# A change to a kernel

A Trainium2 kernel in Tile. Each change is traced through the code before it is run; then its result is given, and at the end why.

## The inputs

From the reference program:

~~~python
kernel_name = 'mk_adj_resnorm_d2_adj_512_871908'
def setup_inputs(seed: int = 0):
    np.random.seed(seed)
    _w = jnp.asarray
    def _rec_inputs():
        import jax
        import jax.numpy as jnp
        _gk = jax.random.key(seed)
        x = -0.001547 + 1.001 * jax.random.normal(jax.random.fold_in(_gk, 1), (128, 128, 512), jnp.float32)
        _a = jax.random.bernoulli(jax.random.fold_in(_gk, 2), 0.0625, (128, 128))
        _a = jnp.logical_or(_a, jnp.swapaxes(_a, -1, -2))
        _a = jnp.logical_or(_a, jnp.eye(128, dtype=bool))
        _af = _a.astype(jnp.float32)
        _af = _af * jax.random.uniform(jax.random.fold_in(_gk, 3), (128, 128), jnp.float32, 0.05, 0.237401)
        adj = _af
        return x, adj
    x, adj = _rec_inputs()
    def _L0_gnn_setup():
        import jax, jax.numpy as jnp
        import numpy as np
        key = jax.random.key(seed)
        k1, k2, k3, k4 = jax.random.split(key, 4)
        B, D, N = (4, 128, 512)
        scale = 1.0 / np.sqrt(2 * D)
        x = jax.random.normal(k1, (B, D, N), dtype=jnp.float32)
        W1 = jax.random.normal(k2, (D, D), dtype=jnp.float32) * scale
        W2 = jax.random.normal(k3, (D, D), dtype=jnp.float32) * scale
        b = jax.random.normal(k4, (D,), dtype=jnp.float32) * scale
        return {'x': x, 'W1': W1, 'W2': W2, 'b': b}
    _L0_gnn_all = _L0_gnn_setup()
    _L0_gnn_in = {k: v for k, v in _L0_gnn_all.items() if k in ('b', )}
    del _L0_gnn_all
    def _L1_gnn_setup():
        import jax, jax.numpy as jnp
        import numpy as np
        B, N, D, H = (16, 1025, 512, 8)
        LN_EPS = 1e-05
        def _make_mask(key, n):
            n_proto = n - 1
            adj = jax.random.bernoulli(key, 0.03, (n_proto, n_proto)).astype(jnp.float32)
            adj = jnp.clip(adj + adj.T + jnp.eye(n_proto, dtype=jnp.float32), 0.0, 1.0)
            mask = jnp.zeros((n, n), dtype=jnp.float32)
            mask = mask.at[0, :].set(1.0).at[:, 0].set(1.0)
            mask = mask.at[1:, 1:].set(adj)
            return mask
        key = jax.random.key(seed)
        ks = jax.random.split(key, 7)
        s = 1.0 / np.sqrt(D)
        return {'x': jax.random.normal(ks[0], (B, N, D), dtype=jnp.float32), 'w_qkv': jax.random.uniform(ks[1], (D, 3 * D), dtype=jnp.float32, minval=-s, maxval=s), 'w_proj': jax.random.uniform(ks[2], (D, D), dtype=jnp.float32, minval=-s, maxval=s), 'b_proj': jnp.zeros((D,), dtype=jnp.float32), 'ln_gamma': jnp.ones((D,), dtype=jnp.float32), 'ln_beta': jnp.zeros((D,), dtype=jnp.float32), 'attn_mask': _make_mask(ks[3], N)}
    _L1_gnn_all = _L1_gnn_setup()
    _L1_gnn_in = {k: v for k, v in _L1_gnn_all.items() if k in ('w_qkv', 'w_proj', 'b_proj', 'ln_gamma', 'ln_beta', )}
    del _L1_gnn_all
    return {
        "x": x,
        "adj": adj,
        "L0_gnn_b": _L0_gnn_in["b"],
        "L1_gnn_w_qkv": _L1_gnn_in["w_qkv"],
        "L1_gnn_w_proj": _L1_gnn_in["w_proj"],
        "L1_gnn_b_proj": _L1_gnn_in["b_proj"],
        "L1_gnn_ln_gamma": _L1_gnn_in["ln_gamma"],
        "L1_gnn_ln_beta": _L1_gnn_in["ln_beta"],
    }
~~~

## The kernel

This version passes the check below.

~~~python
from contextlib import ExitStack
import concourse.bass as bass
import concourse.tile as tile
from concourse import mybir
from concourse.masks import make_identity
from concourse._compat import with_exitstack
FP = mybir.dt.float32
AF = mybir.ActivationFunctionType
ALU = mybir.AluOpType
AX = mybir.AxisListType
H = 8
EPS = 1e-5
MASKED = -1e30
ORDER = ("p1", "p7", "p5", "p6", "p2", "p4", "p3")
B11, T1, B21, B22, T2, T3, T4, KEPT = range(8)
B12 = {"q": T1, "k": T1, "v": T1, "o": KEPT}
RIGHT = {"p1": B11, "p2": B21, "p3": B22, "p4": T4, "p5": T1, "p6": T2, "p7": T3}
BANK = {"p1": "a", "p2": "a", "p7": "c", "p4": "c", "p5": "d", "p3": "d", "p6": "b"}
@with_exitstack
def tile_adj_resnorm_d2(
    ctx: ExitStack,
    tc: tile.TileContext,
    x: bass.AP,
    adj: bass.AP,
    b0: bass.AP,
    w_qkv: bass.AP,
    w_proj: bass.AP,
    b_proj: bass.AP,
    ln_gamma: bass.AP,
    ln_beta: bass.AP,
    out: bass.AP,
):
    nc = tc.nc
    B, T, D = x.shape
    P = 128
    G = 4
    assert T == P and D == 512 and B % G == 0
    NG = B // G
    KC = D // P
    HD = D // H
    HP = H // 2
    scale = HD ** -0.5
    HT = 2 * P
    const = ctx.enter_context(tc.tile_pool(name="const", bufs=1))
    xpool = ctx.enter_context(tc.tile_pool(name="xpool", bufs=17))
    half = ctx.enter_context(tc.tile_pool(name="half", bufs=3))
    work = ctx.enter_context(tc.tile_pool(name="work", bufs=1))
    small = ctx.enter_context(tc.tile_pool(name="small", bufs=6))
    ps_b = ctx.enter_context(tc.tile_pool(name="ps_b", bufs=1, space=bass.MemoryType.PSUM))
    ps_2 = ctx.enter_context(tc.tile_pool(name="ps_2", bufs=1, space=bass.MemoryType.PSUM))
    ps_1 = ctx.enter_context(tc.tile_pool(name="ps_1", bufs=2, space=bass.MemoryType.PSUM))
    xt = {}
    def load_x(b):
        xt[b] = xpool.tile([P, D], FP, tag="xt", name=f"xt_{b}")
        nc.sync.dma_start(xt[b], x[b])
    adj_sb = const.tile([P, P], FP, name="adj_sb")
    b0_sb = const.tile([P, 1], FP, name="b0_sb")
    ident = const.tile([P, P], FP, name="ident")
    make_identity(nc, ident)
    mhalf = const.tile([P, 1], FP, name="mhalf")
    nc.vector.memset(mhalf, -0.5)
    W = {}
    def load_w(name, src):
        w = const.tile([P, 8 if name == "o" else 7, 2, HT], FP, name=f"w_{name}")
        W[name] = w
        s = src.rearrange("(h c p) (d f) -> h p d c f", p=P, c=2, d=2)
        for h in range(2):
            for d in range(2):
                nc.sync.dma_start(w[:, B12[name] if (h, d) == (0, 1) else 2 * h + d], s[h, :, d])
    def weight_sums(name, engines, first=0):
        w, b12 = W[name], B12[name]
        todo = [(T3, B22, b12), (T1, b12, B11), (T2, B22, T1), (T4, B21, T2)]
        for e, (o, i0, i1) in zip(engines, todo[first:]):
            e.tensor_tensor(w[:, o], w[:, i0], w[:, i1], op=ALU.subtract)
    def load_row(vec, name):
        t = const.tile([P, D], FP, name=name)
        nc.sync.dma_start(t, bass.AP(tensor=vec.tensor, offset=vec.offset, ap=[[0, P], [1, D]]))
        return t
    wsrc = {n: w_qkv[:, i * D : (i + 1) * D] for i, n in enumerate(("q", "k", "v"))}
    wsrc["o"] = w_proj
    nc.sync.dma_start(adj_sb, adj)
    load_x(0)
    load_x(1)
    nc.sync.dma_start(b0_sb, b0.rearrange("(p o) -> p o", o=1))
    for b in range(2, G + 2):
        load_x(b)
    load_w("q", wsrc["q"])
    load_w("k", wsrc["k"])
    beta_sb = load_row(ln_beta, "beta_sb")
    load_w("v", wsrc["v"])
    load_x(G + 2)
    load_x(G + 3)
    load_w("o", wsrc["o"])
    bproj_sb = load_row(b_proj, "bproj_sb")
    gamma_sb = load_row(ln_gamma, "gamma_sb")
    adjT_ps = ps_1.tile([P, P], FP, tag="ps1", name="adjT_ps")
    nc.tensor.transpose(adjT_ps, adj_sb, ident)
    adjT = const.tile([P, P], FP, name="adjT")
    nc.scalar.copy(adjT, adjT_ps)
    mask = const.tile([P, P], FP, name="mask")
    mask_b = mask[:, None, :].to_broadcast([P, H, P])
    def stats(src, name):
        st = small.tile([P, 6], FP, tag="bnst", name=f"st_{name}")
        nc.vector.bn_stats(st, src)
        mv = small.tile([P, 2], FP, tag="mv", name=f"mv_{name}", bufs=8)
        nc.vector.bn_aggr(mv, st)
        return mv
    def rstd_of(mv, name):
        r = small.tile([P, 1], FP, tag="rstd", name=f"rstd_{name}", bufs=8)
        nc.gpsimd.tensor_scalar(r, mv[:, 1:2], EPS, None, op0=ALU.add)
        nc.gpsimd.tensor_tensor(r, r, mhalf, op=ALU.pow)
        return r
    norm0 = {}
    pa0 = {}
    def layer0_conv(b, ps=None):
        pa0[b] = ps_1.tile([P, D], FP, tag="ps1", name=f"pa_{b}") if ps is None else ps
        nc.tensor.matmul(pa0[b], adjT, xt[b], start=True, stop=True)
    def layer0_stats(b):
        mv = stats(xt[b], f"0_{b}")
        norm0[b] = mv, rstd_of(mv, f"0_{b}")
    def layer0_shift(b, eng=None):
        eng = eng or nc.gpsimd
        mv, rstd = norm0[b]
        r = small.tile([P, 1], FP, tag="r", name=f"r_{b}")
        nc.vector.tensor_reduce(r, pa0.pop(b), AX.X, ALU.max)
        eng.tensor_scalar(r, r, b0_sb, 0.0, op0=ALU.add, op1=ALU.max)
        m = small.tile([P, 1], FP, tag="m", name=f"m_{b}")
        eng.tensor_tensor(m, mv[:, 0:1], r, op=ALU.add)
        sh = small.tile([P, 1], FP, tag="sh", name=f"sh_{b}")
        eng.tensor_scalar(sh, r, m, rstd, op0=ALU.subtract, op1=ALU.mult)
        norm0[b] = rstd, sh
    def layer0_norm(b):
        rstd, sh = norm0.pop(b)
        nc.scalar.activation(xt[b], xt[b], AF.Identity, bias=sh, scale=rstd)
    xT = {}
    def transpose_x(b):
        h, j = b // 2, b % 2
        if h not in xT:
            xT[h] = half.tile([P, KC, HT], FP, tag="xT", name=f"xT_{h}")
        pt = ps_1.tile([P, KC, P], FP, tag="ps1", name=f"ptx_{b}")
        for c in range(KC):
            nc.tensor.transpose(pt[:, c, :], xt[b][:, c * P : (c + 1) * P], ident)
        nc.scalar.copy(xT[h][:, :, j * P : (j + 1) * P], pt)
    def add_beta(b):
        nc.gpsimd.tensor_tensor(xt[b], xt[b], beta_sb, op=ALU.add)
    lefts = {}
    def left_blocks(key, h0, h1):
        lefts[key] = {"p1": h0[:, 0:2, :], "p2": h0[:, 2:4, :], "a21": h1[:, 0:2, :], "p4": h1[:, 2:4, :]}
    def left_sums(key):
        s = lefts[key]
        def make(p, tag, i0, i1, op, bufs=1):
            s[p] = work.tile([P, 2, HT], FP, tag=tag, name=f"{tag}_{key[0]}{key[1]}", bufs=bufs)
            nc.vector.tensor_tensor(s[p], s[i0], s[i1], op=op)
        make("p7", "s3", "p1", "a21", ALU.subtract)
        make("p5", "s1", "a21", "p4", ALU.add)
        make("p6", "s2", "p5", "p1", ALU.subtract)
        make("p3", "s4", "p2", "p6", ALU.subtract, bufs=2)
    class Block:
        def __init__(self, name, w, left, transposed, dst):
            self.name, self.w, self.left, self.transposed = name, W[w], left, transposed
            self.dst = dst
            self.bank, self.t = {}, {}
        def tmp(self, n):
            self.t[n] = work.tile([P, 2, HT], FP, tag=f"b{n}", name=f"b{n}_{self.name}")
            return self.t[n]
        def multiply(self, p):
            bank, first = BANK[p], BANK[p] not in self.bank
            if first:
                self.bank[bank] = ps_b.tile([P, 2, HT], FP, tag=f"bank_{bank}", name=f"ps{bank}_{self.name}")
            ps, a, w = self.bank[bank], self.left[p], self.w[:, RIGHT[p]]
            for c in range(2):
                cs = slice(c * P, (c + 1) * P)
                for kc in range(2):
                    lhsT, rhs = (w[:, kc, cs], a[:, kc, :]) if self.transposed else (a[:, kc, cs], w[:, kc, :])
                    nc.tensor.matmul(
                        ps[:, c, :], lhsT, rhs, start=(first and c == 0 and kc == 0),
                        stop=(c == 1 and kc == 1), skip_group_check=True,
                    )
        def step(self, p):
            self.multiply(p)
            bank, t = self.bank, self.t
            add = lambda o, i0, i1: nc.vector.tensor_tensor(o, i0, i1, op=ALU.add)
            if p == "p1":
                nc.scalar.copy(self.tmp("t1"), bank["a"])
            elif p == "p7":
                nc.scalar.copy(self.tmp("t7"), bank["c"])
            elif p == "p5":
                add(self.tmp("t57"), bank["d"], t["t7"])
            elif p == "p6":
                add(self.tmp("u2"), bank["b"], t["t1"])
                add(self.dst(1, 1), t["t57"], t["u2"])
            elif p == "p2":
                nc.scalar.copy(self.dst(0, 0), bank["a"])
            elif p == "p4":
                add(self.dst(1, 0), bank["c"], t["u2"])
            elif p == "p3":
                add(self.dst(0, 1), bank["d"], t["u2"])
    qT, kT, vv, oT, oo = {}, {}, {}, {}, {}
    def qk_block(name, store, g):
        for h in (2 * g, 2 * g + 1):
            store[h] = half.tile([P, KC, HT], FP, tag="qkv", name=f"{name}T_{h}", bufs=8)
        dst = lambda t, d: store[2 * g + t][:, 2 * d : 2 * d + 2, :]
        return Block(f"{name}{g}", name, lefts["x", g], True, dst)
    def row_block(name, w, store, left, g, tag, bufs):
        for h in (2 * g, 2 * g + 1):
            store[h] = half.tile([P, 2, D], FP, tag=tag, name=f"{name}_{h}", bufs=bufs)
        dst = lambda t, d: store[2 * g + t][:, :, d * HT : (d + 1) * HT]
        return Block(f"{name}{g}", w, left, False, dst)
    E = {}
    def scores(b):
        h, j = b // 2, b % 2
        ts = slice(j * P, (j + 1) * P)
        psc = ps_2.tile([P, 2, HP, P], FP, tag="ps2", name=f"psc_{b}")
        for hp in range(HP):
            for s in range(2):
                rs = slice(s * HD, (s + 1) * HD)
                nc.tensor.matmul(psc[:, s, hp, :], qT[h][rs, hp, ts], kT[h][rs, hp, ts], start=True, stop=True)
        e = work.tile([P, H, P], FP, tag="e", name=f"e_{b}", bufs=2)
        nc.vector.scalar_tensor_tensor(
            e, psc.rearrange("p s a m -> p (s a) m"), scale, mask_b, op0=ALU.mult, op1=ALU.add,
        )
        nmax = small.tile([P, H], FP, tag="nmax", name=f"nmax_{b}", bufs=2)
        nc.vector.tensor_reduce(nmax, e, AX.X, ALU.max, negate=True)
        E[b] = e, nmax
    def exps(b):
        e, nmax = E[b]
        sums = small.tile([P, H], FP, tag="sums", name=f"sums_{b}", bufs=2)
        for j in range(H):
            nc.scalar.activation(
                e[:, j, :], e[:, j, :], AF.Exp, bias=nmax[:, j : j + 1], accum_out=sums[:, j : j + 1],
            )
        E[b] = e, sums
    def normalize(b):
        e, sums = E[b]
        rsum = small.tile([P, H], FP, tag="rsum", name=f"rsum_{b}", bufs=2)
        nc.vector.reciprocal(rsum, sums)
        nc.vector.tensor_tensor(e, e, rsum[:, :, None].to_broadcast([P, H, P]), op=ALU.mult)
    eT = {}
    def transpose_e(b):
        e, _ = E.pop(b)
        ppt = ps_2.tile([P, H, P], FP, tag="ps2", name=f"ppt_{b}")
        for j in range(H):
            nc.tensor.transpose(ppt[:, j, :], e[:, j, :], ident)
        eT[b] = work.tile([P, H, P], FP, tag="eT", name=f"eT_{b}")
        nc.scalar.copy(eT[b], ppt)
    def attend(b):
        h, j = b // 2, b % 2
        if j == 0:
            oT[h] = half.tile([P, KC, HT], FP, tag="oT", name=f"oT_{h}")
        et = eT.pop(b)
        pav = ps_1.tile([P, HP, P], FP, tag="ps1", name=f"pav_{b}")
        for hp in range(HP):
            for s in range(2):
                hd = 2 * hp + s
                nc.tensor.matmul(
                    pav[s * HD : (s + 1) * HD, hp, :], vv[h][:, j, hd * HD : (hd + 1) * HD],
                    et[:, s * HP + hp, :], start=True, stop=True,
                )
        nc.scalar.copy(oT[h][:, :, j * P : (j + 1) * P], pav)
    F, PO = {}, {}
    def end1(b):
        o = oo[b // 2][:, b % 2, :]
        nc.vector.tensor_tensor(o, PO.pop(b, o), bproj_sb, op=ALU.add)
        mv = stats(o, f"1_{b}")
        F[b] = mv, rstd_of(mv, f"1_{b}")
    def end2(b):
        o = oo[b // 2][:, b % 2, :]
        mv, rstd = F[b]
        t = work.tile([P, D], FP, tag="t", name=f"t_{b}", bufs=2)
        y = xt[b]
        nc.vector.scalar_tensor_tensor(t, o, mv[:, 0:1], gamma_sb, op0=ALU.subtract, op1=ALU.mult)
        nc.vector.tensor_tensor(y, o, y, op=ALU.add)
        nc.vector.scalar_tensor_tensor(y, t, rstd, y, op0=ALU.mult, op1=ALU.add)
        mv2 = stats(y, f"2_{b}")
        rstd2 = rstd_of(mv2, f"2_{b}")
        sh = small.tile([P, 1], FP, tag="sh2", name=f"sh2_{b}")
        nc.gpsimd.tensor_scalar(sh, mv2[:, 0:1], rstd2, -1.0, op0=ALU.mult, op1=ALU.mult)
        F[b] = rstd2, sh
    def end3(b):
        rstd2, sh = F.pop(b)
        y = xt.pop(b)
        nc.scalar.activation(y, y, AF.Identity, bias=sh, scale=rstd2)
        nc.sync.dma_start(out[b], y)
    def plain_o(b):
        h, j = b // 2, b % 2
        if h not in oo:
            oo[h] = half.tile([P, 2, D], FP, tag="o", name=f"o_{h}")
        po = ps_1.tile([P, D], FP, tag="ps1", name=f"po_{b}")
        for d in range(2):
            for kc in range(KC):
                w = W["o"][:, ((B11, KEPT), (B21, B22))[kc // 2][d], kc % 2]
                nc.tensor.matmul(
                    po[:, d * HT : (d + 1) * HT], oT[h][:, kc, j * P : (j + 1) * P], w,
                    start=(d == 0 and kc == 0), stop=(d == 1 and kc == KC - 1), skip_group_check=True,
                )
        PO[b] = po
    events = []
    def at(i, k, f, *a):
        events.append(((i, k), len(events), f, a))
    def x_sums(g):
        left_blocks(("x", g), xT[2 * g], xT[2 * g + 1])
        left_sums(("x", g))
    def o_sums(g):
        left_blocks(("o", g), oT[2 * g], oT[2 * g + 1])
        left_sums(("o", g))
    def block_at(make, places):
        box = []
        at(places[0][0], places[0][1] - 0.5, lambda: box.append(make()))
        for i, k, p in places:
            at(i, k, lambda p=p: box[0].step(p))
    in_slot = lambda i, order=ORDER: [(i, k, p) for k, p in enumerate(order)]
    first_tail = B - G
    for b in range(B):
        g, j = b // G, b % G
        if b < first_tail:
            at(b, 1.1, scores, b)
            at(b, 2.1, exps, b)
            at(b, 5.1, normalize, b)
        if b + 1 < first_tail:
            at(b + 1, 3.1, transpose_e, b)
            at(b + 1, 5.2, attend, b)
        if g >= 1:
            pre = G * (g - 2) + 2 + j
            if b >= 2 * G:
                at(pre - 2, 6.1, load_x, b)
            if b >= G + 2:
                at(pre - 1, 2.2, layer0_conv, b)
            early = b == G
            at(pre - 1 + early, 2.3, layer0_stats, b)
            at(pre - 1 + early, 2.4, layer0_shift, b)
            at(pre, 0.1 + 3 * early, layer0_norm, b)
            at(pre, 4.1, transpose_x, b)
            at(pre, 5.3, add_beta, b)
        post = G * (g + 1) + 2 + j
        if post < first_tail:
            at(post, 0.2, end1, b)
            at(post, 3.2, end2, b)
            at(post, 6.2, end3, b)
    v_block = lambda g: row_block("v", "v", vv, lefts["x", g], g, "qkv", 8)
    o_block = lambda g: row_block("o", "o", oo, lefts["o", g], g, "o", 3)
    for g in range(NG):
        if g >= 1:
            at(G * (g - 1) + 1, 6.3, x_sums, g)
        order = ORDER if g else ("p1", "p2", "p7", "p5", "p6", "p4", "p3")
        block_at(lambda g=g: qk_block("q", qT, g), in_slot(G * (g - 1) + 2, order))
        block_at(lambda g=g: qk_block("k", kT, g), in_slot(G * (g - 1) + 3))
        places = in_slot(G * g)
        if g == 0:
            places = [(i // 7, i % 7, p) for i, p in zip((0, 2, 4, 6, 7, 9, 11), ORDER)]
        if g < NG - 1:
            block_at(lambda g=g: v_block(g), places)
        if g < NG - 2:
            at(G * (g + 1), 6.3, o_sums, g)
            block_at(lambda g=g: o_block(g), in_slot(G * (g + 1) + 1))
    def tail():
        a, b, c, d = range(B - 4, B)
        s, t, u, w = range(B - 8, B - 4)
        v = v_block(NG - 1)
        v.step("p1"); end1(s - 2); v.step("p7"); scores(a); exps(a); v.step("p5")
        v.step("p6"); end2(s - 2); transpose_e(w); v.step("p2"); normalize(a); attend(w)
        end1(s - 1); v.step("p4"); v.step("p3"); o_sums(NG - 2); end3(s - 2)
        o = o_block(NG - 2)
        transpose_e(a); o.step("p1"); scores(b); exps(b); end2(s - 1); attend(a)
        o.step("p7"); plain_o(a); o.step("p5"); normalize(b); transpose_e(b); end3(s - 1)
        end1(a); o.step("p6"); scores(c); exps(c); attend(b); end2(a); o.step("p2"); o.step("p4")
        normalize(c); plain_o(b); transpose_e(c); end3(a); o.step("p3"); end1(b); scores(d); exps(d)
        attend(c); end1(s); end2(b); plain_o(c); end2(s); normalize(d); end3(b); end1(c)
        transpose_e(d); end3(s); end1(t); end2(c); attend(d); end3(c); end2(t); end1(u); end3(t)
        plain_o(d); end2(u); end1(w); end3(u); end1(d); end2(w); end3(w); end2(d); end3(d)
    at(first_tail, 0, tail)
    V, GP = nc.vector, nc.gpsimd
    for b, bank in enumerate("abcd"):
        layer0_conv(b, ps_b.tile([P, D], FP, tag=f"bank_{bank}", name=f"pa_{b}"))
    start_ps = ps_2.tile([P, 2, D], FP, tag="ps2", name="start_ps")
    for b in range(3):
        layer0_stats(b)
    layer0_shift(0, V)
    layer0_norm(0)
    transpose_x(0)
    layer0_conv(G, start_ps[:, 0])
    layer0_shift(1, V)
    layer0_norm(1)
    transpose_x(1)
    layer0_conv(G + 1, start_ps[:, 1])
    layer0_stats(3)
    layer0_shift(2, V)
    layer0_norm(2)
    layer0_shift(3, V)
    layer0_norm(3)
    weight_sums("q", [GP, GP, V, V])
    V.tensor_scalar(mask, adj_sb, 0.0, MASKED, op0=ALU.is_equal, op1=ALU.mult)
    xT[1] = half.tile([P, KC, HT], FP, tag="xT", name="xT_1")
    left_blocks(("x", 0), xT[0], xT[1])
    at(-2, 0.1, transpose_x, 2)
    at(-2, 0.2, transpose_x, 3)
    at(-2, 0.3, left_sums, ("x", 0))
    at(-2, 3.3, lambda: [add_beta(b) for b in range(G)])
    at(-2, 3.5, weight_sums, "k", [GP, GP, GP, GP])
    at(-1, 3.5, weight_sums, "v", [GP, GP, GP, GP])
    at(0, 4.5, weight_sums, "o", [GP, GP, GP, GP])
    for _, _, f, a in sorted(events, key=lambda e: e[:2]):
        f(*a)
    last = {}
    for i in list(nc.cur_bb.bb.instructions):
        if i.engine in last:
            tc.add_manual_dep(
                i, last[i.engine],
                mybir.DependencyInfo(mybir.DependencyClass.NoSync, mybir.DependencyReason.DATA),
                reason="order",
            )
        last[i.engine] = i.name
_INS = [
    "x", "adj", "L0_gnn_b", "L1_gnn_w_qkv", "L1_gnn_w_proj", "L1_gnn_b_proj",
    "L1_gnn_ln_gamma", "L1_gnn_ln_beta",
]
def kernel(**inputs):
    import numpy as _np
    import concourse.bacc as _bacc
    import concourse.tile as _tile
    from concourse.bass_utils import run_bass_kernel_spmd as _run
    nc = _bacc.Bacc("TRN2", target_bir_lowering=False, num_devices=1)
    arrays, args = {}, []
    for name in _INS:
        a = _np.ascontiguousarray(inputs[name])
        arrays[f"in_{name}_dram"] = a
        args.append(nc.dram_tensor(f"in_{name}_dram", a.shape, mybir.dt.from_np(a.dtype), kind="ExternalInput").ap())
    args.append(nc.dram_tensor("out_dram", inputs["x"].shape, FP, kind="ExternalOutput").ap())
    with _tile.TileContext(nc) as tc:
        tile_adj_resnorm_d2(tc, *args)
    r = _run(nc, [arrays], core_ids=[0])
    return r.results[0]["out_dram"]
~~~

## The check

Each version is built for the chip and then run in the instruction-level simulator with its race detector on. The run must end, and the outputs must be finite and agree with the reference within bounds. A version can fail by a data race, a semaphore race, a deadlock, NaN or inf, wrong values, a read of memory that it has not written, or a refusal by the build. The simulator fills memory that was never written with NaN and refuses most reads of bytes that still belong to an earlier tile. Tile gives a tile its slot at its first write; tiles of one tag take their slots in the order in which the code first writes them, while other ready work may be reordered; a deadlock over slots is found when the kernel is built. The race detector takes semaphore waits and drains, with what follows from them, as order. Queue order serves between TensorE's matmuls and transposes, except in the row-tile case below; on another engine it does not order a compute instruction's write after an earlier compute instruction's read, whatever the distance. It also counts as data races, when nothing orders them, two engines on one PSUM bank and 32-partition quadrant, reads included; two matmuls from different row tiles of one tiling mode into one bank and quadrant; and two Pool instructions in which different Q7 cores both read or both write the same 16 partitions, the cores being counted from each operand's start partition. A wait on an engine's compute instruction covers its earlier compute instructions. Most reads of SBUF or PSUM bytes last written under another tensor's name are refused, padding included.

## Change 1, to the kernel above

~~~diff
--- before.py
+++ after.py
@@ -269,7 +269,7 @@
         t = work.tile([P, D], FP, tag="t", name=f"t_{b}", bufs=2)
         y = xt[b]
         nc.vector.scalar_tensor_tensor(t, o, mv[:, 0:1], gamma_sb, op0=ALU.subtract, op1=ALU.mult)
-        nc.vector.tensor_tensor(y, o, y, op=ALU.add)
+        (nc.gpsimd if b >= B - 2 * G else nc.vector).tensor_tensor(y, o, y, op=ALU.add)
         nc.vector.scalar_tensor_tensor(y, t, rstd, y, op0=ALU.mult, op1=ALU.add)
         mv2 = stats(y, f"2_{b}")
         rstd2 = rstd_of(mv2, f"2_{b}")
@@ -319,6 +319,9 @@
         if b + 1 < first_tail:
             at(b + 1, 3.1, transpose_e, b)
             at(b + 1, 5.2, attend, b)
+        elif b + 1 == first_tail:
+            at(b, 5.6, transpose_e, b)
+            at(b, 6.6, attend, b)
         if g >= 1:
             pre = G * (g - 2) + 2 + j
             if b >= 2 * G:
@@ -332,10 +335,15 @@
             at(pre, 4.1, transpose_x, b)
             at(pre, 5.3, add_beta, b)
         post = G * (g + 1) + 2 + j
-        if post < first_tail:
+        if g < NG - 3:
             at(post, 0.2, end1, b)
             at(post, 3.2, end2, b)
             at(post, 6.2, end3, b)
+        elif g == NG - 3:
+            post = G * (g + 1) + 2 + j // 2
+            at(post, 0.2 + j % 2 * 3, end1, b)
+            at(post, 2.2 + j % 2 * 3, end2, b)
+            at(post, 4.2 + j % 2 * 2, end3, b)
     v_block = lambda g: row_block("v", "v", vv, lefts["x", g], g, "qkv", 8)
     o_block = lambda g: row_block("o", "o", oo, lefts["o", g], g, "o", 3)
     for g in range(NG):
@@ -355,18 +363,18 @@
     def tail():
         a, b, c, d = range(B - 4, B)
         s, t, u, w = range(B - 8, B - 4)
+        o_sums(NG - 2)
+        o = o_block(NG - 2)
+        o.step("p1"); o.step("p7"); scores(a); exps(a); o.step("p5"); o.step("p6"); normalize(a)
+        scores(b); exps(b); o.step("p2"); o.step("p4"); transpose_e(a); normalize(b); o.step("p3")
         v = v_block(NG - 1)
-        v.step("p1"); end1(s - 2); v.step("p7"); scores(a); exps(a); v.step("p5")
-        v.step("p6"); end2(s - 2); transpose_e(w); v.step("p2"); normalize(a); attend(w)
-        end1(s - 1); v.step("p4"); v.step("p3"); o_sums(NG - 2); end3(s - 2)
-        o = o_block(NG - 2)
-        transpose_e(a); o.step("p1"); scores(b); exps(b); end2(s - 1); attend(a)
-        o.step("p7"); plain_o(a); o.step("p5"); normalize(b); transpose_e(b); end3(s - 1)
-        end1(a); o.step("p6"); scores(c); exps(c); attend(b); end2(a); o.step("p2"); o.step("p4")
-        normalize(c); plain_o(b); transpose_e(c); end3(a); o.step("p3"); end1(b); scores(d); exps(d)
-        attend(c); end1(s); end2(b); plain_o(c); end2(s); normalize(d); end3(b); end1(c)
-        transpose_e(d); end3(s); end1(t); end2(c); attend(d); end3(c); end2(t); end1(u); end3(t)
-        plain_o(d); end2(u); end1(w); end3(u); end1(d); end2(w); end3(w); end2(d); end3(d)
+        v.step("p1"); end1(s); v.step("p7"); end2(s); v.step("p5"); end1(t); v.step("p6"); end3(s)
+        v.step("p2"); end2(t); transpose_e(b); v.step("p4"); end1(u); v.step("p3"); end3(t)
+        scores(c); exps(c); attend(a); end2(u); plain_o(a); end1(w); end3(u)
+        attend(b); end2(w); normalize(c); scores(d); exps(d); plain_o(b); end1(a); end3(w)
+        transpose_e(c); end2(a); end1(b); normalize(d); end3(a); attend(c); end2(b)
+        plain_o(c); end3(b); transpose_e(d); end1(c); attend(d); end2(c); plain_o(d); end3(c)
+        end1(d); end2(d); end3(d)
     at(first_tail, 0, tail)
     V, GP = nc.vector, nc.gpsimd
     for b, bank in enumerate("abcd"):
~~~

### Trace

1. The diff, hunk by hunk.
 - `end2`: the add `y = o + y` goes to `nc.gpsimd` for `b >= B - 2 * G`. Buffers: tags `o` and `xt`.
 - Event loop: `transpose_e` and `attend` of the last in-loop batch move into slot 123 at 5.6 and 6.6. Tags `e`, `ps2`, `eT`, `ps1`, `oT`.
 - End events: `g < NG - 3` keeps the old places; `g == NG - 3` packs two batches a slot. Tags `o`, `t`, `mv`, `xt`.
 - `tail()`: `o_sums(NG - 2)` and the o block now come before `v_block(NG - 1)`, and the rest is reordered. Tags `s1` to `s4`, the four PSUM banks, `e`, `eT`, `ps1`, `ps2`, `o`, `oT`, `qkv`.

2. Constants: B = 128, G = 4, NG = 32, `first_tail` = 124. In the tail a..d = 124..127 and s, t, u, w = 120..123. The loop at the end of the kernel chains every instruction to the previous one of its engine, so each engine runs in code order. A first write that needs a slot is therefore safe when every access to the tile it displaces stands earlier in the code, and stops for ever when the displaced tile's last access stands behind it in a dependent chain.

3. Is the Pool add legal? For b = 120..127, `o` is a slice of `oo[b // 2]` from `half` and `y` is `xt[b]`, both SBUF. The Trainium skill's PSUM page bars GpSimd from PSUM, and `end1` has already put the PSUM value of `po` into `o`. The operands all start at partition 0, and each Q7 core serves its own 16 partitions. `y` is next read by `scalar_tensor_tensor(y, t, rstd, y, ...)` on Vector, a tracked dependency. This closes.

4. Do slots 122 and 123 have their data? For g = 29, `post` = 122, 122, 123, 123 for b = 116..119. The o block of g = 29 runs in slot 121, k = 0 to 6, so `oo[58]` and `oo[59]` are complete before `end1(116)` at (122, 0.2). For b = 117 the places are 3.2, 5.2 and 6.2, in order. For g = 28 the last post is 121. The old tail's `s - 2` and `s - 1` (118, 119) are now events at 123, so none is lost or doubled. This closes.

5. Batch 123: `scores` at (123, 1.1), `normalize` at 5.1, `transpose_e` at 5.6, `attend` at 6.6. Batch 122 has `transpose_e` at 3.1 and `attend` at 5.2. `eT` has one slot: `eT_122` is last read at 5.2, before `eT_123` is written at 5.6. `ps2` goes psc_123, ppt_122, ppt_123, each read before the next. `oT[61]` is whole before the tail. This closes.

6. Tags `s1`, `s2`, `s3` at the start of the tail. `left_sums` has `work.tile([P, 2, HT], FP, tag=tag, ..., bufs=bufs)` with `bufs=1` for `s3`, `s1` and `s2`; the tag carries no key, so the x sums and the o sums share one slot each. Who holds the slot when `o_sums(30)` runs? `x_sums(31)` is at (4·30 + 1, 6.3) = (121, 6.3) and writes s3_x31, s1_x31, s2_x31. Their readers are the q block of g = 31 in slot 122, the k block in slot 123, and the v block of g = 31, because `v_block` passes `lefts["x", g]`.

7. In steady state the order is x sums, q, k, v in slot 4g, then `o_sums(g - 1)` at (4g, 6.3), the o block in slot 4g + 1, and the next x sums at (4g + 1, 6.3). With g = 10: x_sums at (37, 6.3), v in slot 40, o_sums(9) at (40, 6.3). Each owner is finished before the next writes. The old tail kept this: `v.step("p3")` stood before `o_sums(NG - 2)`.

8. The new tail begins `o_sums(NG - 2)`, whose first instruction is the Vector subtract into s3_o30. It needs the only `s3` slot, and that is released after the last access to s3_x31, the matmuls of `v.step("p7")`. On TensorE those come after `o.step("p7")`, whose matmuls take `self.left["p7"]` = s3_o30. So:
 - the s3_o30 write waits for v p7;
 - v p7 is behind o p7 on TensorE;
 - o p7 waits for the s3_o30 write.
 The cycle is closed.

9. Could something break that cycle? A second slot would, but only `s4` is given `bufs=2`. Reordering TensorE cannot, since the manual dependencies chain its instructions. `s1` and `s2` meet the same cycle through p5 and p6. It is independent of timing, and a deadlock over slots is found when the kernel is built.

10. Remaining places: `eT` in the tail. `transpose_e(a)` writes eT_124; its reader `attend(a)` stands after `transpose_e(b)`, which needs the same single slot for eT_125. The ScalarE copy of ppt_125 thus waits for `attend(a)`. On TensorE `attend(a)` is behind `scores(c)`, whose psc_126 needs the one `ps2` slot that ppt_125 holds until that copy. This is a second closed cycle, met later.

11. `o` tag, three slots: oo[61], oo[60], then oo[62] at `end1(a)` and oo[63] at `end1(c)`; `end2` of s to w all precede `end1(a)`, so it closes. `ps1`, two slots: po_124 with pav_125, then po_124 with po_125, and `end1(a)` and `end1(b)` precede `attend(c)`. It closes too. `e`, two slots: `transpose_e(a)` and `transpose_e(b)` precede `scores(c)`. No fault.

12. Weighing: the `s3` cycle is certain on every schedule and comes first in the tail; the `eT` and `ps2` cycle is certain as well and later. No race or value question is reached. The forecast is that the build stops on a deadlock over slots, with s3_o30 waiting for a tile that the later v block still reads.

Verdict before the run: it deadlocks (chance of passing: 2 in 100).

### Result

The version deadlocked.

~~~text
DeadlockException: Deadlock detected!
Tile s3_o30_18301 (needed by I-18302, InstTensorTensor from kernel.py::153) is waiting for a slot of tag 's3' of pool 'work' (bufs=1); all of that tag's slots are held by s3_x31_17995.
If the tiles on a line above must be live at the same time, raise bufs= for their tag or give some of them another tag.
  line 436, in kernel: with _tile.TileContext(nc) as tc:
~~~

## Trying a fix

Step 8 found it: s3_o30 waits for the single s3 slot, held by s3_x31, whose last reader is v p7. Tag xt has 17 slots, eight live here, so the last o sums can live there. Step 10's eT cycle needs transpose_e(b) behind attend(a).

~~~diff
--- before.py
+++ after.py
@@ -150,5 +150,9 @@
         s = lefts[key]
         def make(p, tag, i0, i1, op, bufs=1):
-            s[p] = work.tile([P, 2, HT], FP, tag=tag, name=f"{tag}_{key[0]}{key[1]}", bufs=bufs)
+            spare = key == ("o", NG - 2)
+            s[p] = (xpool if spare else work).tile(
+                [P, 2, HT], FP, tag="xt" if spare else tag,
+                name=f"{tag}_{key[0]}{key[1]}", bufs=17 if spare else bufs,
+            )
             nc.vector.tensor_tensor(s[p], s[i0], s[i1], op=op)
         make("p7", "s3", "p1", "a21", ALU.subtract)
@@ -370,6 +374,6 @@
         v = v_block(NG - 1)
         v.step("p1"); end1(s); v.step("p7"); end2(s); v.step("p5"); end1(t); v.step("p6"); end3(s)
-        v.step("p2"); end2(t); transpose_e(b); v.step("p4"); end1(u); v.step("p3"); end3(t)
-        scores(c); exps(c); attend(a); end2(u); plain_o(a); end1(w); end3(u)
+        v.step("p2"); end2(t); v.step("p4"); end1(u); v.step("p3"); end3(t)
+        scores(c); exps(c); attend(a); transpose_e(b); end2(u); plain_o(a); end1(w); end3(u)
         attend(b); end2(w); normalize(c); scores(d); exps(d); plain_o(b); end1(a); end3(w)
         transpose_e(c); end2(a); end1(b); normalize(d); end3(a); attend(c); end2(b)
~~~

The four o30 sums are [P, 2, HT], the 2 KiB of an xt tile, so no space is added. With xt_120 to xt_127 they make 12 of 17 slots, and every xt load precedes them. The copy into eT_125 now follows attend(a), while psc_126 takes ps2 after ppt_124 is copied. e keeps two slots. The remaining risks are two tile shapes under one tag and a further cycle or race in the reordered tail; both look small. Chance of passing: 87 in 100.

The patched version passed the check.

The run confirms that the patched tail builds and passes, not on a chip. It cures the slot cycle and keeps o ahead of v. It gives up `transpose_e(b)` inside the v block and ties `left_sums` to the free `xt` slots of the last o sums. The two edits were not tested apart, so the second is not proven necessary. The try says that step 10's cycle needs `transpose_e(b)` behind `attend(a)`, which is too strict: `attend(a)` ahead of `scores(c)` would open the cycle too, and so would a second `eT` slot, space permitting.

## Why change 1 failed

A tile whose tag has one slot can be written only after the last access to its previous owner, and that access must not stand behind the new tile's own readers in an engine's chained order. The rule comes from `bufs=1` together with the manual dependencies. Before the change, `v.step("p3")` stood before `o_sums(NG - 2)`, so the old sums were finished first.

On a chip. The build stops while the instructions are being ordered, so no program exists and nothing reaches a chip.

The trace in hindsight. Step 8 decided it, on the slot sharing found in step 6. One clause of step 3 is false for half of its batches: only 124..127 have a `po`, while for 120..123 the o block writes `o` itself and `PO.pop(b, o)` returns `o`; both operands are in SBUF all the same, so its conclusion stands. The recounts agree: x_sums(31) at 4·30 + 1 = 121, and posts 122, 122, 123, 123 for b = 116..119.

Step 10's second cycle follows from the code, but no run shows it: the first build stopped earlier, and the patched version had both edits. There `attend(a)` stands before `transpose_e(b)`, so one `eT` slot is enough. The patched version keeps the Pool add, the packed end events and the early events of batch 123, and its pass bears out the conclusions of steps 3, 4 and 5. Step 11 was drawn for the order before the patch; its tags `o`, `ps1` and `e` passed in the patched order.

To carry over. When a reorder moves one block's producer ahead of another block's last reader, list every tag the two share whose slots would all be held, and check, along each engine's fixed order and the dependencies between engines, that at least one held tile's last access, for which the new tile can wait, does not itself wait for anything that needs the new tile.
